# A change to a kernel

A Trainium2 kernel in raw Bass. Each change is traced through the code before it is run; then its result is given, and at the end why.

## The inputs

From the reference program:

~~~python
kernel_name = 'mk_metaformer_d4_conv_nhwc128_r4_e77193'
~~~

The reference program's inputs, by name, type and shape:

~~~text
x: float32 [2, 32, 32, 32]
L0_conv_in_proj_w: float32 [128, 32]
L0_conv_conv_w: float32 [64, 1, 3, 3]
L0_conv_conv_b: float32 [64]
L0_conv_x_proj_w: float32 [4, 40, 64]
L0_conv_dt_projs_w: float32 [4, 64, 8]
L0_conv_dt_projs_b: float32 [4, 64]
L0_conv_A_logs: float32 [256, 16]
L0_conv_Ds: float32 [256]
L0_conv_ln_w: float32 [64]
L0_conv_ln_b: float32 [64]
L0_conv_out_proj_w: float32 [32, 64]
L0_ffn_W: float32 [32, 32]
L0_ffn_V: float32 [32, 32]
L0_ffn_gamma: float32 [32]
L0_ffn_beta: float32 [32]
L1_conv_W: float32 [3, 3, 32, 32]
L1_conv_beta: float32 [3]
L1_conv_v: float32 [3]
L1_conv_bias: float32 [3]
L1_ffn_gate_w: float32 [16, 32]
L1_ffn_gate_b: float32 [16]
L1_ffn_weight1: float32 [16, 33, 128]
L1_ffn_weight2: float32 [16, 129, 32]
L2_conv_coefs: float32 [32, 32, 15]
L2_conv_bias: float32 [1, 1, 1, 32]
L2_conv_diag_bias: float32 [1, 1, 1, 32]
L2_ffn_W: float32 [32, 32]
L2_ffn_V: float32 [32, 32]
L2_ffn_gamma: float32 [32]
L2_ffn_beta: float32 [32]
L3_conv_Wq: float32 [32, 32]
L3_conv_Wk: float32 [32, 32]
L3_conv_Wv: float32 [32, 32]
L3_conv_pos1: float32 [1, 1, 2, 64, 64]
L3_conv_pos2: float32 [1, 1, 2, 16, 16]
L3_conv_pos3: float32 [1, 1, 2, 256, 256]
L3_conv_pos4: float32 [1, 1, 2, 4, 4]
L3_conv_Wo: float32 [32, 32]
L3_conv_bo: float32 [32]
L3_ffn_gate_w: float32 [16, 32]
L3_ffn_gate_b: float32 [16]
L3_ffn_weight1: float32 [16, 33, 128]
L3_ffn_weight2: float32 [16, 129, 32]
~~~

## The kernel

This version passes the check below. Parts that the changes do not touch are left out, as marked.

~~~python
import itertools
import numpy as np
import concourse.bass as bass
from concourse import mybir
from contextlib import ExitStack
F32 = mybir.dt.float32
BF16 = mybir.dt.bfloat16
I32 = mybir.dt.int32
ACT = mybir.ActivationFunctionType
ALU = mybir.AluOpType
AX_X = mybir.AxisListType.X
NB, SIDE, C = 2, 32, 32
T = SIDE * SIDE
R = NB * C
D = 64
NS = 16
WIN = 8
NW = (SIDE // WIN) ** 2
POS = WIN * WIN
L = NB * POS
RANK = 8
BANK = 512
E, HID, TOPK = 16, 128, 8
MARK = -3e38
NLEV = 5
# ... lines 26 to 43 left out
def build_program(nc, io):
    with ExitStack() as ctx:
        sig = Signals(nc, ctx)
        chain_n = {"dve": 0, "act": 0, "pool": 0}
        def sb(name, shape, dt=F32, stack=ctx):
            return stack.enter_context(nc.sbuf_tensor(name, shape, dt))
# ... lines 50 to 57 left out
        ident = sb("ident", [128, 128])
# ... lines 59 to 63 left out
        xn = xn_one[0:R]
        xn_tok = sb("xn_tok", [128, T // 128, R])
# ... lines 66 to 69 left out
        def keep_streaming(pe, dump, n):
            for _ in range(n):
                pe.matmul(dump, stream[:, 0:128], stream[:], start=True, stop=True)
# ... lines 73 to 141 left out
            def wait_out(self, eng, h=1):
                eng.wait_ge(sig["ln_out"], 2 * self.k + h + 1)
            def wait_tokens(self, eng):
                eng.wait_ge(sig["ln_scaled"], 2 * self.k + 2)
        with ExitStack() as st:
# ... lines 147 to 166 left out
            with ExitStack() as s2:
# ... lines 168 to 177 left out
                acc = sb("acc", [128, SIDE // 2, SIDE], stack=s2)
                pick_f = y_l[0:96, 0:2].rearrange("p k w d -> p (k w d)").rearrange("p (n m) -> p n m", n=NS)
                with ExitStack() as s3:
                    p_a = ps("p_a", [128, T], stack=s3)
# ... lines 182 to 185 left out
                    norm = Norm(p_a, p_b, eps6, x_tok)
# ... lines 187 to 191 left out
                    with nc.Block() as block:
                        @block.sync
                        def _(sp):
# ... lines 195 to 199 left out
                            for t, n in ((w_bc, "w_bc"), (xw, "xw"), (dtw, "dtw"), (b_dt, "b_dt"), (perm, "perm"),
                                         (skip, "skip"), (pick_f, "pick"), (w_out, "w_out"),
                                         (ln_w, "ln_w"), (ln_b, "ln_b"), (unperm, "unperm")):
                                sp.dma_start(t[:] if t is not pick_f else t, io[n]).then_inc(sig["load_scan"], 16)
                            sp.wait_ge(sig["load_scan"], 16 * 11)
# ... lines 205 to 219 left out
                        def _(pe):
# ... lines 221 to 232 left out
                            for h in range(2):
                                c = slice(h * BANK, (h + 1) * BANK)
                                norm.wait_out(pe, h)
                                pe.matmul(p_v[:, c], w_in[:, 0], xn[:, c], start=True, stop=True).then_inc(sig["xv"], 1)
# ... lines 237 to 247 left out
                        def _(dve):
# ... lines 249 to 258 left out
                            dve.scalar_tensor_tensor(acc[:], tap_rows(8, MID, MID), w_conv[:, 8:9], acc[:], ALU.mult, ALU.add).then_inc(sig["conv_lower"], 1)
# ... lines 260 to 288 left out
                with ExitStack() as s3:
                    p_t = ps("p_t", [L, NW * D], stack=s3)
                    p_w = ps("p_w", [128, 128], stack=s3)
                    p_s = ps("p_s", [128, 4, BANK], stack=s3)
                    NPAIR = NW // 2
                    with nc.Block() as block:
# ... lines 295 to 305 left out
                        def _(pe):
                            for w in range(NW):
                                for b in range(NB):
                                    rows = slice(b * D, (b + 1) * D)
# ... lines 310 to 331 left out
                        def _(dve):
# ... lines 333 to 336 left out
                            for back in range(2):
                                rows = slice(back * D, (back + 1) * D)
# ... lines 339 to 344 left out
                        def _(act):
                            act.activation(ln_one[:, 0:1], ln_one[:, 0:1], ACT.Ln, bias=1.0)
                            act.activation(ln_one[:, 1:2], ln_one[:, 1:2], ACT.Exp).then_inc(sig["ln_one"], 1)
                            for i in range(1, NPAIR, 2):
                                act.wait_ge(sig["seq_made"], i + 1)
                                copy_seq(i, act.copy).then_inc(sig["seq_copied_odd"], 1)
                with ExitStack() as s3:
# ... lines 352 to 362 left out
                    with nc.Block() as block:
# ... lines 364 to 377 left out
                        def _(act):
                            act.wait_ge(sig["ln_one"], 1)
                            for i in range(NCH):
                                k, c = cols(i)
                                act.wait_ge(sig["step_made"], i + 1)
                                act.activation(ex[:, k, c], p_d[:, i % 4], ACT.Abs, bias=b_dt[:, k:k + 1]).then_inc(sig["abs"], 1)
                                act.activation(above[:, k, c], p_d[:, i % 4], ACT.Relu, bias=b_dt[:, k:k + 1]).then_inc(sig["step_read"], 1)
                                act.wait_ge(sig["abs"], i + 1)
                                act.activation(ex[:, k, c], ex[:, k, c], ACT.Exp, scale=-1.0).then_inc(sig["exp_neg"], 1)
# ... lines 387 to 390 left out
                            for i in range(NCH):
                                k, c = cols(i)
                                act.activation(step[:, k, c], ex[:, k, c], ACT.Ln, bias=1.0).then_inc(sig["log1"], 1)
# ... lines 394 to 427 left out
                        def _(sp):
                            for i, s in enumerate(("part_hi", "part_mid", "part_lo")):
                                sp.wait_ge(sig[s], 4)
                                for k in range(2):
                                    for dst, row in ((b_parts, 0), (c_parts, 32)):
                                        sp.dma_start(dst[32 * i:32 * i + 32, k], part[i][k * R + row:k * R + row + 32]).then_inc(sig["parts_stacked"], 16)
                            sp.wait_ge(sig["parts_stacked"], 192)
            with ExitStack() as s2:
                UC = NW * L // 2
# ... lines 437 to 452 left out
                p_o = p_bb[:, 1]
# ... lines 454 to 473 left out
                with nc.Block() as block:
                    @block.tensor
                    def _(pe):
# ... lines 477 to 541 left out
                        for h in range(2):
                            pe.wait_ge(sig["y_normed"], h + 1)
                            for w in range(HW8 * h, HW8 * (h + 1)):
                                for b in range(NB):
                                    rows = slice(b * POS, (b + 1) * POS)
# ... lines 547 to 556 left out
                    def _(act):
                        def read_y(g):
                            act.wait_ge(sig["y_summed"], (g + 1) * NS)
                            act.copy(group_out(g, 0, HW8), group_in(0, HW8)).then_inc(sig["y_read"], 1)
                        def decays(u):
# ... lines 562 to 566 left out
                            src = step[:, k, c0:c0 + UC].rearrange("p (w l) -> p w l", l=L)
# ... lines 568 to 571 left out
                            act.activation(dst[:, :, 1:L], src[:, :, 1:L], ACT.Exp, scale=decay[:, k, n:n + 1]).then_inc(sig["d_a"], 1)
# ... lines 573 to 598 left out
                        def roots(h):
                            w = slice(HW8 * h, HW8 * (h + 1))
                            act.wait_ge(sig["y_sqsum"], h + 1)
                            act.activation(stat[:, 2, w], stat[:, 1, w], ACT.Sqrt, bias=eps5[:, 0:1], scale=1.0 / D).then_inc(sig["y_sd"], 1)
                        def scale_shift(h):
                            act.wait_ge(sig["y_turned"], h + 1)
                            for wy in (2 * h, 2 * h + 1):
                                src = p_img[:, 4 * wy * POS:(4 * wy + 4) * POS].rearrange("p (w y x) -> p y w x", w=4, y=WIN)
                                dst = y_img[:, WIN * wy:WIN * wy + WIN].rearrange("p y (w x) -> p y w x", w=4)
                                act.activation(dst, src, ACT.Identity, bias=ln_b[:, 0:1], scale=ln_w[:, 0:1]).then_inc(sig["y_scaled"], 1)
                        squares(0)
                        roots(0)
                        for i, w in enumerate((0, 4)):
                            act.wait_ge(sig["y_last"], i + 1)
                            act.copy(group_out(3, w, 4), group_in(w, 4)).then_inc(sig["y_last_read"], 1)
# ... lines 614 to 618 left out
                    def _(dve):
# ... lines 620 to 636 left out
                        half = lambda h: slice(HW8 * h, HW8 * (h + 1))
                        spread = lambda n, w: stat[:, n, w].rearrange("p (w a) -> p w a", a=1).broadcast_to([L, HW8, D])
                        def centre(h, src):
# ... lines 640 to 642 left out
                            dve.tensor_tensor(y_tok[:, w], src, spread(0, w), ALU.subtract).then_inc(sig["y_centred"], 1)
                        def normalise(h):
                            w = half(h)
                            dve.wait_ge(sig["y_squared"], h + 1)
                            dve.tensor_reduce(stat[:, 1, w], y_sq[:, w], AX_X, ALU.add).then_inc(sig["y_sqsum"], 1)
# ... lines 648 to 690 left out
def more(nc, io, loc):
    ctx, sig, sb, ps, chain, unchain, Norm = (loc[k] for k in ("ctx", "sig", "sb", "ps", "chain", "unchain", "Norm"))
    keep_streaming, stream = loc["keep_streaming"], loc["stream"]
    x, xn, ident, eps5, eps6, ones64, xn_tok = (loc[k] for k in ("x", "xn", "ident", "eps5", "eps6", "ones64", "xn_tok"))
    xn_one = loc["xn_one"]
    ln_sq = loc["ln_sq"]
    def halves():
        return [(h, slice(h * BANK, (h + 1) * BANK)) for h in range(2)]
    def recurrent(tag, swept, use, beside):
        per_use = {"load": 48}
        s = lambda name: sig["rec_" + name] if name not in ("state", "preact") else sig[tag + name]
        at = lambda name, n: (s(name), use * per_use.get(name, 1) + n)
        with ExitStack() as st:
# ... lines 704 to 711 left out
            with ExitStack() as s2:
                p_a = ps(tag + "p_a", [128, T], stack=s2)
# ... lines 714 to 717 left out
                norm = Norm(p_a, p_b, eps5)
                with nc.Block() as block:
                    @block.sync
                    def _(sp):
                        for t, src in ((w, io[tag + "_W"]), (v, io[tag + "_V"]), (gb, io[tag + "_gb"])):
                            sp.dma_start(t[:], src).then_inc(s("load"), 16)
                        beside.load(sp)
                        sp.wait_ge(*at("load", 48))
                    @block.tensor
                    def _(pe):
# ... lines 728 to 731 left out
                        norm.wait_out(pe, 1)
                        for h, c in halves():
                            for b in range(NB):
                                rows = slice(b * C, (b + 1) * C)
# ... lines 736 to 747 left out
                    def _(dve):
# ... lines 749 to 757 left out
                        dve.wait_ge(*at("sd", 1))
# ... lines 759 to 768 left out
                    def _(act):
                        norm.act(act)
                        act.wait_ge(*at("stats", 1))
                        act.activation(mv[hi, 4:5], mv[hi, 1:2], ACT.Sqrt, bias=eps5[hi, 0:1]).then_inc(s("sd"), 1)
# ... lines 773 to 780 left out
            with ExitStack() as s2:
                p_z = ps(tag + "p_z", [128, 2, BANK], stack=s2)
                if not swept:
# ... lines 784 to 787 left out
                    with nc.Block() as block:
                        @block.tensor
                        def _(pe):
# ... lines 791 to 806 left out
                            ns, columns = next(others)
                            for t in range(T):
# ... lines 809 to 814 left out
                                if t == BULK + 5:
                                    assert not columns
                                    others = itertools.chain(others, front.pe_bulk(pe))
                                    ns, columns = next(others, (0, 0))
                                if t > HALF + 4 and columns and goes(ns, columns):
                                    beats.append((ns, columns + 8))
                                    ns, columns = next(others, (0, 0))
                                    continue
                                if t > HALF + 4 and not columns:
                                    ns, columns = next(others, (0, 0))
# ... lines 825 to 845 left out
                else:
# ... lines 847 to 863 left out
                    with nc.Block() as block:
# ... lines 865 to 908 left out
                        def _(dve):
# ... lines 910 to 918 left out
                            dve.tensor_reduce(count[:], differ[:].rearrange("p n b -> p (n b)"), AX_X, ALU.max).then_inc(s("differ"), 1)
# ... lines 920 to 925 left out
            with nc.Block() as block:
# ... lines 927 to 935 left out
                def _(act):
                    act.activation(xn[C:R], by_batch[0:C, 1:T + 1, 1], ACT.Copy).then_inc(s("moved"), 1)
    with ExitStack() as st:
# ... lines 939 to 954 left out
        class Filter:
            def load(self, sp):
                sp.dma_start(wf[:], io["bin_w"]).then_inc(sig["load_bin"], 16)
                sp.dma_start(sc[:], io["bin_s"]).then_inc(sig["load_bin"], 16)
# ... lines 959 to 964 left out
            def dve_spread(self, dve, link, p):
                dve.wait_ge(sig["load_bin"], 32)
                dve.tensor_reduce(sm[:, 0:1], wf[:], AX_X, ALU.add).then_inc(sig["w_sum"], 1)
# ... lines 968 to 971 left out
            def act_root(self, act, p):
                act.wait_ge(sig["w_sqtotal"], 1)
                act.activation(sm[:, 3:4], p[0:R, T - 1:T], ACT.Sqrt, scale=1.0 / N_ALL).then_inc(sig["w_sd"], 1)
# ... lines 975 to 980 left out
            def dve_solve(self, dve, link, p):
# ... lines 982 to 997 left out
                for k in range(NLEV):
# ... lines 999 to 1001 left out
                    rows = row[:].rearrange("p (a b) -> p a b", a=1).broadcast_to([R, NLEV, NLEV + 1])
# ... lines 1003 to 1022 left out
        p_a = ps("b1p_a", [128, T], stack=st)
        p_b = ps("b1p_b", [128, T], stack=st)
        p_c = ps("b1p_c", [128, 2, BANK], stack=st)
        PART = BANK // 2
        norm = Norm(p_a, p_b, eps6)
# ... lines 1028 to 1030 left out
        with nc.Block() as block:
# ... lines 1032 to 1035 left out
            def _(pe):
                norm.pe(pe, 11)
                norm.wait_out(pe)
# ... lines 1039 to 1050 left out
            def _(act):
# ... lines 1052 to 1056 left out
                act.copy(further, inner).then_inc(sig["acts_further"], 1)
            @block.vector
            def _(dve):
                link = chain(dve, "dve")
                norm.dve(dve)
                norm.wait_out(dve)
                for n in range(NACT):
                    dve.tensor_scalar(sg[:, n], xn[:], shift(n), -0.5, ALU.add, ALU.add).then_inc(sig["act_in"], 1)
# ... lines 1065 to 1080 left out
    def experts(tag, use):
        per_use = {"load": 96, "logits": 4, "weights": 2, "w_turned": 2, "w_tok": 2, "pool_read": 2, "spread": 2}
        s = lambda name: sig["moe_" + name]
        at = lambda name, n: (s(name), use * per_use.get(name, 1) + n)
        G = NB * E
        NTG = T // 128
        with ExitStack() as st:
# ... lines 1088 to 1106 left out
            p_a = ps(tag + "p_a", [128, T], stack=st)
# ... lines 1108 to 1110 left out
            norm = Norm(p_a, p_b, eps5)
            p_l = p_l2[0:G].rearrange("p h n -> p (h n)")
            p_m = p_a[0:G]
            p_pool, p_e, p_r = p_a[0:R, 0:G], p_b[0:C, BANK:BANK + G], p_a[0:G, BANK:BANK + C]
            p_x = [p_l2[h * R:(h + 1) * R, h] for h in range(2)]
            PER = NTG // 2
            with nc.Block() as block:
                @block.sync
                def _(sp):
                    for t, n in ((gate, tag + "_gate"), (w1, tag + "_w1"), (w2, tag + "_w2"), (b2, tag + "_b2"), (own, "own")):
                        sp.dma_start(t[:], io[n]).then_inc(s("load"), 16)
                    sp.dma_start(pooled[3 * C:], io["own_one"]).then_inc(s("load"), 16)
                    sp.wait_ge(*at("load", 96))
# ... lines 1124 to 1127 left out
                def _(pe):
# ... lines 1129 to 1131 left out
                    for h, c in halves():
                        norm.wait_out(pe, h)
# ... lines 1134 to 1160 left out
                    pe.transpose(p_r, outs[:].rearrange("p b e -> p (b e)"), ident[0:C, 0:C]).then_inc(s("out_turned"), 1)
# ... lines 1162 to 1172 left out
                def _(act):
# ... lines 1174 to 1177 left out
                    act.activation(pr[:], p_m, ACT.Exp, bias=small[:, 0:1], accum_out=small[:, 1:2]).then_inc(s("exp"), 1)
# ... lines 1179 to 1181 left out
                    take_pooled(1, act.copy)
# ... lines 1183 to 1185 left out
                def _(dve):
                    link = chain(dve, "dve")
                    norm.dve(dve)
                    for h, c in halves():
# ... lines 1190 to 1196 left out
                    pick_out(slice(0, BANK))
                    link(dve.reciprocal(small[:, 2:3], small[:, 1:2]))
                    dve.tensor_scalar(shares[:], ident[0:G, 0:G], small[:, 2:3], None, ALU.mult).then_inc(s("weights"), 1)
                    pick_out(slice(BANK, T)).then_inc(s("weights"), 1)
# ... lines 1201 to 1205 left out
                    take_pooled(0, dve.tensor_copy)
                    dve.wait_ge(*at("expert_out", 1))
                    dve.wait_ge(*at("load", 96))
                    dve.tensor_tensor(outs[:], p_e.rearrange("p (e b) -> p b e", b=NB),
                                      b2[:].rearrange("p (a e) -> p a e", a=1).broadcast_to([C, NB, E]), ALU.add).then_inc(s("biased"), 1)
                    dve.wait_ge(*at("out_turned", 1))
                    for b in range(NB):
                        ins = dve.tensor_scalar(outb[:, b], p_r, own[:, b:b + 1], small[:, 2:3], ALU.mult, ALU.mult)
                    ins.then_inc(s("outb"), 1)
                    for h, c in halves():
                        dve.wait_ge(*at("spread", h + 1))
# ... lines 1217 to 1301 stand in the diff
        HEADS = 2
        HC = C // 4 // HEADS
        JC = NB * HEADS * HC
        NJ = NB * HEADS
        KEYS = 256
        W1, W3 = (SIDE // 8) ** 2, (SIDE // 16) ** 2
        WITHIN = {2: 0, 0: 1}
        aq = sb("aq", [128, 2, 128], stack=st)
        ak = sb("ak", [128, 2, 128], stack=st)
        aqk = sb("aqk", [128, 2, 128], stack=st)
        E3C = NB * 3 * HEADS * HC
# ... lines 1313 to 1328 left out
        vv = sb("vv", [128, 2, NTG, NJ, 32], stack=st)
# ... lines 1330 to 1332 left out
        scored = sb("scored", [128, EARLY, NJ, KEYS], stack=st)
        weights = sb("weights", [128, EARLY, 2, BANK], stack=st)
        nmx = sb("anmx", [128, NU, NJ, 2], stack=st)
# ... lines 1336 to 1369 left out
        def entries(u):
            g, t = units[u]
            for j in range(NJ):
                for n in range(1 if g == 2 else 2):
                    c = slice(0, KEYS) if g == 2 else slice(n * 128, (n + 1) * 128)
                    bias = pos3[:, t % 2, j % 2] if g == 2 else pos1[:, j % 2]
                    yield j, n, c, bias
        def score(pe, dst, u, j, n=0):
            g, t = units[u]
            rows = slice(32 * j, 32 * j + 32)
# ... lines 1380 to 1384 left out
        def score_half(pe, dst, u, j, n):
            t = units[u][1]
            rows = slice(32 * j, 32 * j + 32)
            k0 = t // 2 * KEYS + n * 128
            return pe.matmul(dst[:, n * 128:(n + 1) * 128], q[rows, 0, t * 128:(t + 1) * 128], xo[rows, 0, k0:k0 + 128], start=True, stop=True)
        def biased(dve, banks, u):
            last = 0 if units[u][0] == 2 else 1
            for j, n, c, bias in entries(u):
                if n == 0:
                    dve.wait_ge(sig["at_scores"], NJ * u + j + 1)
                ins = dve.tensor_tensor_reduce(scored[:, u % EARLY, j, c], banks[j][:, c], bias, 1.0, 3e38, ALU.add, ALU.min, nmx[:, u, j, n:n + 1])
                if n == last:
                    ins.then_inc(sig["at_max"], 1)
        def shifted(dve, u):
            dve.wait_ge(sig["at_max"], NJ * (u + 1))
# ... lines 1400 to 1411 left out
        class Front:
            @staticmethod
            def load(sp):
                loads = [(aq, "at_q"), (ak, "at_k"), (av, "at_v"), (ae1, "at_e1"), (ae3, "at_e3"), (pos1, "pos1"), (pos2, "pos2"),
                         (pos3, "pos3"), (pos4, "pos4"), (abo, "at_bo"), (ao, "at_o"), (aow, "at_ow"), (centre, "centre"), (spread_var, "spread_var")]
                for t, n in loads:
                    sp.dma_start(t if n in ("at_v", "at_e3") else t[:], io[n]).then_inc(sig["load_at"], 16)
# ... lines 1419 to 1426 left out
            def add_states(self, eng, part):
# ... lines 1428 to 1430 left out
                eng.tensor_copy(xn[C:R, c], self.by_batch[0:C, states, 1]).then_inc(sig["part_added"], 1)
                eng.tensor_tensor(x[0:C, c], x[0:C, c], self.by_batch[0:C, states, 0], ALU.add).then_inc(sig["part_added"], 1)
                eng.wait_ge(sig["part_added"], 3 * part + 1)
                eng.tensor_tensor(x[C:R, c], x[C:R, c], xn[C:R, c], ALU.add).then_inc(sig["part_added"], 1)
# ... lines 1435 to 1455 left out
            def norm(self, dve, link, part):
# ... lines 1457 to 1459 left out
                turned = by_token(self.p_tok[:, a * R:b * R])
# ... lines 1461 to 1487 left out
            def centre_old(self, pe):
                pe.wait_ge(sig["weights_in"], 2 * EARLY)
                pe.matmul(self.p_tok[:, 0:128], centre[:, 0], x[:, T - 128:T], start=True, stop=False).then_inc(sig["last_centred"], 1)
# ... lines 1491 to 1497 left out
            def norm_last(self, dve, link):
# ... lines 1499 to 1505 left out
                for g in self.ORDER[2]:
                    side = 8 if g == 0 else 16
                    rows = lambda t: t.rearrange("p (y v x) -> p v y x", v=SIDE // side, x=side)
# ... lines 1509 to 1524 left out
            def copy_queries(self, dve, part, g, src):
                a, b = self.PARTS[part]
                for r, n, dst in strips(g, q[:, WITHIN[g]], 4 * a, 4 * (b - a)):
                    rows = src[:, r * SIDE:(r + n) * SIDE].rearrange("p (v y x) -> p v y x", y=n, x=8 if g == 0 else 16)
# ... lines 1529 to 1547 left out
            def score_early(self, pe, u):
                for n in range(2):
# ... lines 1550 to 1553 left out
                    if n == 0 and 0 < u < FIRST:
                        pe.wait_ge(sig["at_max"], NJ * u)
# ... lines 1556 to 1646 left out
            def pe_bulk(self, pe):
# ... lines 1648 to 1653 left out
                pe.wait_ge(sig["at_max"], NJ * FIRST)
# ... lines 1655 to 1709 left out
            def rest(self, p_z):
                p_tok, p_back, p_q, p_e = self.p_tok, self.p_back, self.p_q, self.p_e
                p_t, p_o = p_z, p_e[:, 1]
# ... lines 1713 to 1715 left out
                RUNS = ((2, 0, 0, 8), (0, 0, 8, 12), (0, 1, 12, 16), (2, 1, 16, 24))
# ... lines 1717 to 1728 left out
                with nc.Block() as block:
                    @block.tensor
                    def _(pe):
# ... lines 1732 to 1761 left out
                        def turn_run(i):
                            pe.wait_ge(sig["at_raw"], i + 1)
                            free(f"o{i}")
                            for t in range(4):
                                last = pe.transpose(ring(f"o{i}")[:, t * 128:(t + 1) * 128], raw[:, i % 2, t * 128:(t + 1) * 128], ident[:])
                            last.then_inc(sig["ring_made"], 1)
                        def turn_run_back(i):
                            was_read(pe, f"o{i}")
                            free(f"b{i}")
                            for t in range(4):
                                last = pe.transpose(ring(f"b{i}")[0:32, t * 128:(t + 1) * 128], o_norm[:, i % 2, t], ident[:])
                            last.then_inc(sig["ring_made"], 1)
                        def mix_run(i):
                            g, half, _, _ = RUNS[i]
                            was_read(pe, f"b{i}")
                            pe.matmul(p_x[half], aow[:, WITHIN[g]], og[:, i % 2], start=(i in (0, 2)), stop=(i == 3)).then_inc(sig["at_mixed"], 1)
                        def late_scores(u):
                            for j, n in [(j, n) for j in range(NJ) for n in range(1 if units[u][0] == 2 else 2)]:
                                if n == 0 and u > EARLY:
                                    pe.wait_ge(sig["at_max"], NJ * (u - 1) + j + 1)
# ... lines 1782 to 1784 left out
                        def turn_across(name, n):
                            pe.wait_ge(sig["cross_normed"], 2 - n)
                            free(name)
                            pe.transpose(ring(name)[:, 0:128], o_tok[:, n], ident[:]).then_inc(sig["ring_made"], 1)
                        def mix_across1(half):
                            was_read(pe, "x1")
                            for w in range(8 * half, 8 * half + 8):
                                pixels = p_x[w // 8].rearrange("p (u y v x) -> p u v y x", y=8, x=8, v=4)
                                for b in range(NB):
                                    pe.matmul(pixels[b * C:(b + 1) * C, w // 4 % 2, w % 4], ao[:, 1, w * C:(w + 1) * C], o_chan[:, 1, b * 64:(b + 1) * 64],
                                              start=False, stop=False)
                        def mix_across3():
                            was_read(pe, "x3")
                            for t in range(NTG):
                                dst = p_x[t % 4 // 2].rearrange("p (y v x) -> p v y x", y=16, x=16, v=2)[:, t % 2, 8 * (t // 4):8 * (t // 4) + 8]
# ... lines 1800 to 1807 stand in the diff
                        for k, g in enumerate((0, 2)):
                            for _ in self.project(pe, 2, g, p_q[:, k], 4 + k + 1):
                                pass
                        self.last_across(pe, *self.half_pieces())
                        pe.wait_ge(sig["qk_read"], 7)
                        late_scores(7)
                        values(6)
                        values(7)
                        self.last_values(pe, p_v)
                        values(8)
                        values(9)
# ... lines 1819 to 1837 left out
                        values(17)
                        late_scores(10)
                        turn(18)
                        turn(19)
                        mix_run(1)
                        values(18)
                        values(19)
                        turn_run(2)
                        late_scores(11)
                        turn(20)
                        turn(21)
# ... lines 1849 to 1861 stand in the diff
                        mix_across1(1)
                        mix_across3()
                        mix_run(3)
                    @block.vector
                    def _(dve):
                        link = chain(dve, "dve")
                        def summed(dst, prod, nth):
                            dve.wait_ge(sig["at_prod"], nth)
                            link(dve.tensor_reduce(dst, prod, AX_X, ALU.add))
                        def scores(dst, stat, pos_, lead):
                            rows, keys = dst.shape[1], dst.shape[2]
                            folded = dst.rearrange("p r k -> p (r k)").rearrange("p (a m) -> p a m", a=lead)
                            bias = pos_.rearrange("p (a m) -> p a m", a=1).broadcast_to([128, lead, pos_.shape[1]])
                            link(dve.scalar_tensor_tensor(folded, folded, HC_SCALE, bias, ALU.mult, ALU.add))
                            link(dve.tensor_reduce(stat, dst, AX_X, ALU.max))
                            dve.tensor_tensor(dst, dst, stat.rearrange("p (r a) -> p r a", a=1).broadcast_to([128, rows, keys]),
                                              ALU.subtract).then_inc(sig["across_shifted"], 1)
                        def scores1(h):
                            n = W1 * W1
                            rows = slice(h * W1, (h + 1) * W1)
                            summed(sc1[:, rows].rearrange("p r k -> p (r k)"), prod1[:, h].rearrange("p (m c) -> p m c", c=HC), h + 1)
                            scores(sc1[:, rows], st1[:, 0, rows], pos2[:, h * n:(h + 1) * n], 1)
# ... lines 1884 to 1886 left out
                        def sums(src, stat, nth):
                            dve.wait_ge(sig["at_exp_across"], nth)
                            link(dve.tensor_reduce(stat[:, 1], src, AX_X, ALU.add))
                            link(dve.reciprocal(stat[:, 2], stat[:, 1]))
                        def finish1(h):
                            n = W1 * HC
                            rows = slice(h * W1, (h + 1) * W1)
                            sums(sc1[:, rows], st1[:, :, rows], h + 1)
                            outs = prod1[:, h, 0:n]
                            summed(outs, pv1[:, h].rearrange("p (m j) -> p m j", j=W1), 4 + h)
                            over_ = st1[:, 2, rows].rearrange("p (w a) -> p w a", a=1)
# ... lines 1898 to 1911 left out
                        def divide(i):
# ... lines 1913 to 1915 left out
                            src = ring(f"o{i}").rearrange("p (t j c) -> p t j c", t=4, c=32)
                            over = rden[:, i % 2].rearrange("p (t j a) -> p t j a", t=4, a=1)
                            link(dve.reciprocal(over, src[:, :, :, HC:HC + 1]))
                            dve.tensor_tensor(o_norm[:, i % 2, :, 0:16].rearrange("p t (j c) -> p t j c", c=HC), src[:, :, :, 0:HC],
                                              over.broadcast_to([128, 4, NJ, HC]), ALU.mult).then_inc(read_sem(f"o{i}"), 1)
# ... lines 1921 to 1949 left out
                    def _(act):
                        def early_exponentials(u):
                            act.activation(weights[:, u], weights[:, u], ACT.Exp, scale=-1.0).then_inc(sig["at_exp"], 1)
                        def exponentials(u):
                            for j, n, c, _ in entries(u):
                                act.wait_ge(sig["at_max"], NJ * u + j + 1)
# ... lines 1956 to 1958 left out
                        def late_weights(s):
# ... lines 1960 to 1962 left out
                            if u in BY_ACT:
                                act.copy(weights[:, u % EARLY, n], ring(f"s{s}")).then_inc(read_sem(f"s{s}"), 1)
                            else:
                                act.activation(weights[:, u % EARLY, n], ring(f"s{s}"), ACT.Exp, scale=-1.0).then_inc(read_sem(f"s{s}"), 1)
                        def raw_copy(i):
# ... lines 1968 to 1970 left out
                            act.copy(raw[:, i % 2], p_o).then_inc(sig["at_raw"], 1)
                        def copy_run(i):
                            g, half, _, _ = RUNS[i]
# ... lines 1974 to 1977 left out
                            src = ring(f"b{i}")[0:32].rearrange("p (u v y x) -> p u v y x", v=SIDE // side, y=side, x=side)
# ... lines 1979 to 1985 left out
                        def copy_across_out(name, n):
                            made(act, name)
                            act.copy(o_chan[:, n], ring(name)[:, 0:128]).then_inc(read_sem(name), 1)
# ... lines 1989 to 2049 left out
    with ExitStack() as st:
        o_tok = sb("o_tok", [128, T // 128, NB, C], stack=st)
        p_o = ps("fp_o", [128, T // 128 * R], stack=st)
        with nc.Block() as block:
# ... lines 2054 to 2059 left out
            def _(dve):
                dve.wait_ge(sig["out_turned"], 1)
                dve.tensor_copy(o_tok[:].rearrange("p j b c -> p (j b c)"), p_o[:]).then_inc(sig["out_tok"], 1)
            @block.sync
            def _(sp):
                sp.wait_ge(sig["out_tok"], 1)
                for b in range(NB):
                    sp.dma_start(io["out"][b].rearrange("(j p) c -> p j c", p=128), o_tok[:, :, b, :]).then_inc(sig["stored"], 16)
                sp.wait_ge(sig["stored"], 32)
def scan_orders():
# ... lines 2070 to 2081 left out
    along = np.argsort(np.array([curve(WIN, i, j) for j in range(WIN) for i in range(WIN)]))
    rows = [(b, int(q)) for q in along for b in range(NB)]
# ... lines 2084 to 2123 left out
    return np.concatenate([v, v], axis=0)
# ... lines 2125 to 2130 left out
def pack(i):
# ... lines 2132 to 2139 left out
    w_bc = np.zeros((2, D, 2, 2, 2, NS), np.float32)
# ... lines 2141 to 2144 left out
    a["w_bc"] = w_bc.reshape(2 * D, 2, 4 * NS)
    a["xw"] = xp[:, :RANK].transpose(1, 0, 2)
    a["dtw"] = i[p + "dt_projs_w"].transpose(2, 0, 1)
    a["b_dt"] = i[p + "dt_projs_b"].reshape(2, 2, D).transpose(0, 2, 1).reshape(128, 2)
    a["a_log"] = i[p + "A_logs"].reshape(2, 2, D, NS).transpose(0, 2, 1, 3).reshape(128, 2, NS)
    a["skip"] = np.broadcast_to(i[p + "Ds"].reshape(1, 4, D), (L, 4, D))
    a["w_out"] = two(i[p + "out_proj_w"].T)
    a["ln_w"] = twice(i[p + "ln_w"].reshape(D, 1))
    a["ln_b"] = twice(i[p + "ln_b"].reshape(D, 1))
    for l in ("L0", "L2"):
        a[l + "_W"] = twice(i[l + "_ffn_W"].T)
        v = np.zeros((2 * C, 128), np.float32)
        v[:C, :C] = i[l + "_ffn_V"].T
        v[C:, :C] = np.eye(C, dtype=np.float32)
        a[l + "_V"] = v
        gb = np.zeros((2 * C, 2), np.float32)
        gb[C:, 0] = i[l + "_ffn_gamma"]
        gb[C:, 1] = i[l + "_ffn_beta"]
        a[l + "_gb"] = gb
    a["bin_w"] = twice(i["L1_conv_W"].transpose(2, 0, 1, 3).reshape(C, 9 * C))
    a["bin_s"] = column(np.concatenate([i["L1_conv_beta"], i["L1_conv_v"], i["L1_conv_bias"]]), R)
    for l in ("L1", "L3"):
        a[l + "_gate"] = np.concatenate([two(i[l + "_ffn_gate_w"].T), np.tile(i[l + "_ffn_gate_b"].reshape(1, E), (1, NB))])
        w = i[l + "_ffn_weight1"]
        o = np.zeros((3 * C + 3, 6, HID), np.float32)
        for e in range(E):
            o[e % 3 * C:(e % 3 + 1) * C, e // 3] = w[e, :C]
            o[3 * C + e % 3, e // 3] = w[e, C]
        a[l + "_w1"] = o
        a[l + "_w2"] = i[l + "_ffn_weight2"][:, :HID].transpose(1, 0, 2)
# ... lines 2175 to 2180 stand in the diff
    ok = np.zeros((2, 2, 32, 2, 2, 2, C), np.float32)
    for b in range(2):
        oq[b, :, :4, :, b, 0] = w["q"][:, [2, 0]].transpose(2, 3, 1, 0)
        for h in range(2):
            ok[b, h, :4, :, b, h] = w["k"][:, [2, 0], h].transpose(2, 1, 0)
    a["at_q"] = oq.reshape(128, 2, 128)
    a["at_k"] = ok.reshape(128, 2, 128)
    o = np.zeros((2, C, 2, 2, 8), np.float32)
    e1 = np.zeros((2, C, 2, 3, 8), np.float32)
    for b in range(2):
        o[b, :, :, b] = w["v"][:, [2, 0]].reshape(C, 2, 8)
        for t, n in enumerate("qkv"):
            e1[b, :, b, t] = w[n][:, 1].reshape(C, 8)
    a["at_v"] = every_other(o.reshape(2 * C, 2, 16))
    a["at_e1"] = every_other(e1.reshape(2 * C, 2, 24))
    e3 = np.zeros((2, C, 2, 3, 8), np.float32)
    for b in range(2):
        for t, n in enumerate("qkv"):
            e3[b, :, b, t] = w[n][:, 3].reshape(C, 8)
    a["at_e3"] = every_other(e3.reshape(2 * C, 48))
    wo = i["L3_conv_Wo"].reshape(4, 8, C)
    o = np.zeros((2, 128, 512), np.float32)
# ... lines 2203 to 2208 left out
    o = np.zeros((32, 2, 2, C), np.float32)
    for b in range(2):
        for n, g in enumerate((2, 0)):
            o[b * 8:(b + 1) * 8, n, b] = wo[g]
    a["at_ow"] = o.reshape(32, 2, 2 * C)
    a["at_bo"] = twice(i["L3_conv_bo"].reshape(C, 1))
    pos = i["L3_conv_pos1"].reshape(2, 64, 64)
    o = np.full((128, 2, 128), MASKED, np.float32)
# ... lines 2217 to 2223 left out
def kernel(**inputs):
# ... lines 2225 to 2228 left out
    io = {n: nc.dram_tensor(f"in_{n}", a.shape, mybir.dt.from_np(a.dtype), kind="ExternalInput").ap()
          for n, a in arrays.items()}
    io["out"] = nc.dram_tensor("out_x", (NB, T, C), F32, kind="ExternalOutput").ap()
# ... lines 2232 to 2234 left out
~~~

## The check

Each version is built for the chip and then run in the instruction-level simulator with its race detector on. The run must end, and the outputs must be finite and agree with the reference within bounds. A version can fail by a data race, a semaphore race, a deadlock, NaN or inf, wrong values, a read of memory that it has not written, or a refusal by the build. The simulator fills memory that was never written with NaN and refuses most reads of bytes that still belong to an earlier tile.

## Change 1, to the kernel above

~~~diff
--- before.py
+++ after.py
@@ -1217,85 +1217,84 @@
                         dve.tensor_tensor(x[:, c], x[:, c], p_x[h], ALU.add)
                     unchain(link, "dve")
     experts("L1", 0)
+    NSUM = 3 * SIDE + 2
     with ExitStack() as st:
         ew = sb("ew", [R, NBASIS, R], stack=st)
         eb = sb("eb", [R, 2], stack=st)
-        sr = sb("sr", [R, SIDE], stack=st)
-        scl = sb("scl", [R, SIDE], stack=st)
-        dg = sb("dg", [R, SIDE], stack=st)
-        tot = sb("tot", [R, 2], stack=st)
+        esum = sb("esum", [128, T // 128, NSUM], stack=st)
+        sums = sb("sums", [R, NSUM], stack=st)
+        sr, scl, dg = (sums[:, k * SIDE:(k + 1) * SIDE] for k in range(3))
+        sd, sa = (sums[:, 3 * SIDE + k:3 * SIDE + k + 1].broadcast_to([R, SIDE]) for k in range(2))
         rc = sb("rc", [R, 3, SIDE], stack=st)
-        acc = sb("eacc", [R, SIDE, SIDE], stack=st)
-        low = sb("elow", [R, SIDE, SIDE], stack=st)
+        low = sb("elow", [R, T], stack=st)
         p_a = ps("e2p_a", [128, T], stack=st)
         p_b = ps("e2p_b", [128, T], stack=st)
         p_c = ps("e2p_c", [128, 2, BANK], stack=st)
         p_r = ps("e2p_r", [128, 2, BANK], stack=st)
+        p_s = p_a[0:R, 0:NSUM]
         norm = Norm(p_a, p_b, eps6)
-        xi = xn[:].rearrange("p (i j) -> p i j", j=SIDE)
         with nc.Block() as block:
             @block.sync
             def _(sp):
                 sp.dma_start(ew[:], io["eq_w"]).then_inc(sig["load_eq"], 16)
                 sp.dma_start(eb[:], io["eq_b"]).then_inc(sig["load_eq"], 16)
-                sp.wait_ge(sig["load_eq"], 32)
+                sp.dma_start(esum[:], io["eq_sum"]).then_inc(sig["load_eq"], 16)
+                sp.wait_ge(sig["load_eq"], 48)
             @block.tensor
             def _(pe):
                 norm.pe(pe, 6)
-                pe.wait_ge(sig["load_eq"], 32)
-                norm.wait_out(pe)
+                pe.wait_ge(sig["load_eq"], 48)
+                for j in range(T // 128):
+                    last = pe.matmul(p_s, xn_tok[:, j], esum[:, j], start=(j == 0), stop=(j == T // 128 - 1))
+                last.then_inc(sig["eq_sums"], 1)
                 turned = xn[:].rearrange("p (i j) -> p j i", j=SIDE)
                 half = lambda h: (p_c[h * R:(h + 1) * R, h], 16 * h)
+                norm.wait_out(pe)
                 for h, c in halves():
                     pe.matmul(half(h)[0], ew[:, 9], xn[:, c], start=True, stop=False)
+                pe.wait_ge(sig["eq_sums"], 2)
+                bias = lambda k: eb[:, k:k + 1].broadcast_to([R, SIDE])
+                along = [(ew[:, 8], sr), (ew[:, 7], scl), (ew[:, 11], dg), (ew[:, 13], sd), (ew[:, 14], sa), (ident[0:R, 0:R], bias(0))]
+                diagonal = [(ew[:, 2], sr), (ew[:, 3], scl), (ew[:, 0], dg), (ew[:, 1], sd), (ew[:, 4], sa), (ident[0:R, 0:R], bias(1))]
+                down = [(ew[:, 5], scl), (ew[:, 6], sr), (ew[:, 12], dg)]
+                for n in range(6):
+                    for rows, terms in ((slice(0, R), along), (slice(R, 2 * R), diagonal)):
+                        k, what = terms[n]
+                        pe.matmul(p_r[rows, 0, 0:SIDE], k, what, start=(n == 0), stop=(n == 5))
+                for n, (k, what) in enumerate(down):
+                    last = pe.matmul(p_r[0:R, 0, SIDE:2 * SIDE], k, what, start=(n == 0), stop=(n == 2))
+                last.then_inc(sig["eq_lines"], 1)
                 for h in range(2):
-                    last = pe.matmul(half(h)[0], ew[:, 10], turned[:, 16 * h:16 * h + 16], start=False, stop=True)
-                last.then_inc(sig["eq_full"], 1)
-                pe.wait_ge(sig["eq_sums"], 1)
-                sd = tot[:, 0:1].broadcast_to([R, SIDE])
-                sa = tot[:, 1:2].broadcast_to([R, SIDE])
-                along = [(8, sr[:]), (7, scl[:]), (11, dg[:]), (13, sd), (14, sa)]
-                down = [(5, scl[:]), (6, sr[:]), (12, dg[:])]
-                diagonal = [(2, sr[:]), (3, scl[:]), (0, dg[:]), (1, sd), (4, sa)]
-                for n in range(5):
-                    for rows, terms in ((slice(0, R), along), (slice(R, 2 * R), diagonal)):
-                        k, src = terms[n]
-                        last = pe.matmul(p_r[rows, 0, 0:SIDE], ew[:, k], src, start=(n == 0), stop=(n == 4))
-                last.then_inc(sig["eq_lines"], 1)
-                for n, (k, src) in enumerate(down):
-                    last = pe.matmul(p_r[0:R, 1, 0:SIDE], ew[:, k], src, start=(n == 0), stop=(n == 2))
-                last.then_inc(sig["eq_lines"], 1)
-                keep_streaming(pe, norm.dump, 17)
+                    pe.matmul(half(h)[0], ew[:, 10], turned[:, 16 * h:16 * h + 16], start=False, stop=False)
+                keep_streaming(pe, norm.dump, 2)
+                pe.wait_ge(sig["eq_lines"], 3)
+                rows_of = lambda h: rc[:, 0, 16 * h:16 * h + 16].rearrange("p (i a) -> p i a", a=1).broadcast_to([R, 16, SIDE])
+                columns = rc[:, 1].rearrange("p (a j) -> p a j", a=1).broadcast_to([R, 16, SIDE])
+                for h in range(2):
+                    pe.matmul(half(h)[0][:, 16 * h:16 * h + 15 * (SIDE + 1) + 1:SIDE + 1], ident[0:R, 0:R], rc[:, 2, 16 * h:16 * h + 16], start=False, stop=False)
+                for h in range(2):
+                    pe.matmul(half(h)[0], ident[0:R, 0:R], rows_of(h), start=False, stop=False)
+                for h in range(2):
+                    pe.matmul(half(h)[0], ident[0:R, 0:R], columns, start=False, stop=True).then_inc(sig["eq_full"], 1)
+                keep_streaming(pe, norm.dump, 12)
             @block.scalar
             def _(act):
                 norm.act(act)
+                act.wait_ge(sig["eq_lines"], 1)
+                act.copy(rc[:, 2], p_r[R:2 * R, 0, 0:SIDE]).then_inc(sig["eq_lines"], 1)
             @block.vector
             def _(dve):
                 link = chain(dve, "dve")
                 norm.dve(dve)
-                norm.wait_out(dve)
-                dve.tensor_reduce(scl[:], xn[:].rearrange("p (i j) -> p j i", j=SIDE), AX_X, ALU.add)
-                link(dve.tensor_reduce(sr[:], xi, AX_X, ALU.add))
-                link(dve.tensor_copy(dg[:], xn[:, 0:T:SIDE + 1]))
-                link(dve.tensor_reduce(tot[:, 0:1], dg[:], AX_X, ALU.add))
-                dve.tensor_reduce(tot[:, 1:2], sr[:], AX_X, ALU.add).then_inc(sig["eq_sums"], 1)
+                dve.wait_ge(sig["eq_sums"], 1)
+                dve.tensor_copy(sums[:], p_s).then_inc(sig["eq_sums"], 1)
                 dve.wait_ge(sig["eq_lines"], 1)
-                dve.wait_ge(sig["load_eq"], 32)
-                link(dve.tensor_scalar(rc[:, 0], p_r[0:R, 0, 0:SIDE], eb[:, 0:1], None, ALU.add))
-                dve.wait_ge(sig["eq_full"], 1)
-                along = rc[:, 0].rearrange("p (i a) -> p i a", a=1).broadcast_to([R, SIDE, SIDE])
-                down = rc[:, 1].rearrange("p (a j) -> p a j", a=1).broadcast_to([R, SIDE, SIDE])
-                for h in range(2):
-                    i = slice(16 * h, 16 * h + 16)
-                    dve.tensor_tensor(acc[:, i], p_c[h * R:(h + 1) * R, h].rearrange("p (i j) -> p i j", j=SIDE), along[:, i], ALU.add)
-                link(dve.tensor_scalar(rc[:, 2], p_r[R:2 * R, 0, 0:SIDE], eb[:, 1:2], None, ALU.add))
-                dve.wait_ge(sig["eq_lines"], 2)
-                link(dve.tensor_copy(rc[:, 1], p_r[0:R, 1, 0:SIDE]))
-                link(dve.tensor_tensor(acc[:], acc[:], down, ALU.add))
-                diag = acc[:].rearrange("p i j -> p (i j)")[:, 0:T:SIDE + 1]
-                link(dve.tensor_tensor(diag, diag, rc[:, 2], ALU.add))
-                link(dve.scalar_tensor_tensor(low[:], acc[:], 0.01, acc[:], ALU.mult, ALU.max))
-                dve.tensor_tensor(x[:], x[:], low[:].rearrange("p i j -> p (i j)"), ALU.add)
+                dve.tensor_copy(rc[:, 0:2].rearrange("p k j -> p (k j)"), p_r[0:R, 0, 0:2 * SIDE]).then_inc(sig["eq_lines"], 1)
+                for h, c in halves():
+                    dve.wait_ge(sig["eq_full"], h + 1)
+                    out = p_c[h * R:(h + 1) * R, h]
+                    link(dve.scalar_tensor_tensor(low[:, c], out, 0.01, out, ALU.mult, ALU.max))
+                    dve.tensor_tensor(x[:, c], x[:, c], low[:, c], ALU.add)
                 unchain(link, "dve")
     with ExitStack() as st:
         NTG = T // 128
@@ -1800,8 +1799,9 @@
                                 last = pe.matmul(dst, ao[:, 0, t * R:(t + 1) * R], o_chan[:, 0], start=False, stop=(t == 5))
                             last.then_inc(sig["at_mixed"], 1)
                         self.centre_new(pe)
+                        keep_streaming(pe, p_o, 4)
                         self.sum_squares(pe)
-                        keep_streaming(pe, p_o, 1)
+                        keep_streaming(pe, p_o, 2)
                         for s in range(6):
                             values(s)
                             keep_streaming(pe, p_q[:, 1], 2)
@@ -1849,13 +1849,18 @@
                         turn_run_back(2)
                         values(20)
                         values(21)
+                        pe.wait_ge(sig["at_max"], NJ * 12)
+                        keep_streaming(pe, self.p_tok[:], 5)
                         mix_run(2)
                         turn(22)
                         turn(23)
+                        keep_streaming(pe, self.p_tok[:], 2)
                         values(22)
                         values(23)
+                        keep_streaming(pe, self.p_tok[:], 2)
                         turn_across("x1", 1)
                         turn_run(3)
+                        keep_streaming(pe, self.p_tok[:], 1)
                         mix_across1(0)
                         turn_across("x3", 0)
                         turn_run_back(3)
@@ -2175,6 +2180,11 @@
         a[l + "_b2"] = i[l + "_ffn_weight2"][:, HID].T
     cf = i["L2_conv_coefs"]
     a["eq_w"] = two(cf.transpose(0, 2, 1))
+    i_of, j_of = np.divmod(np.arange(T).reshape(T // 128, 128).T, SIDE)
+    line = np.arange(SIDE)
+    on = (i_of == j_of)[:, :, None]
+    a["eq_sum"] = np.concatenate([i_of[:, :, None] == line, j_of[:, :, None] == line, on & (i_of[:, :, None] == line),
+                                  on, np.ones((128, T // 128, 1), bool)], axis=2).astype(np.float32)
     a["eq_b"] = twice(np.stack([i["L2_conv_bias"].reshape(C), i["L2_conv_diag_bias"].reshape(C)], axis=1))
     w = {n: i["L3_conv_W" + n].reshape(C, 4, 2, 4) for n in "qkv"}
     oq = np.zeros((2, 2, 32, 2, 2, 2, C), np.float32)
~~~

### Trace

1. The hunks, in order.
 - L2 mixer, buffers: `sr`, `scl`, `dg` and `tot` become slices of `sums` [64, 98]; `esum` [128, 8, 98] is added; `acc` goes; `low` becomes [64, 1024]; `p_s = p_a[0:R, 0:98]`.
 - L2 sync: a third load, so `load_eq` ends at 48.
 - L2 PE: line sums by matmul; biases, diagonal, rows and columns are added in PSUM; `down` moves from bank 1 to bank 0 of `p_r`, columns 32:64.
 - L2 ACT and DVE: two copies out of `p_r`, then a leaky maximum read straight from `p_c`.
 - Attention: `keep_streaming` on `p_o` (4 and 2), then on `self.p_tok` (5, 2, 2, 1) after a wait for `at_max` at `NJ * 12`.
 - `pack`: adds `a["eq_sum"]`.

2. Loads. Three DMAs add 16 each, and PE waits for 48, the full total. `ew`, `eb` and `esum` are now read only by PE, so DVE's dropped `load_eq` wait protected only its old `eb` reads. A full count means that all the data landed, so these operands are complete.

3. Token indexing. `np.arange(1024).reshape(8, 128).T` makes entry [p, j] equal j*128+p. At p=0, j=0 the pair is (0,0); at p=5, j=4 the token is 517, pair (16,5); at p=127, j=7 it is 1023, pair (31,31). The widths are 32+32+32+1+1 = 98 = `NSUM`. The columns give row sum, column sum, diagonal, diagonal sum and total, matching the slices 0:32, 32:64, 64:96, 96 and 97. `xn_tok[:, j]` is [128, 64] and `esum[:, j]` is [128, 98], so the product is [64, 98], 392 bytes of one bank. `start` falls on j=0 and `stop` on j=7.

4. Does PE read `xn_tok` before it is normalised? There is no explicit `wait_tokens(pe)` in front of the sums. `norm.pe(pe, 6)` stands there, and its body is left out. The output in channel layout comes through PE after `ln_scaled`, judging by the `Norm` interface, but the waits themselves are not printed. The same block decides whether `p_a` is free of its readers. Nothing printed shows either being violated.

5. `eq_sums`. PE's eighth matmul makes it 1; DVE waits for 1, copies `p_s` to `sums` and makes it 2; PE waits for 2 before using `sr`. DVE's increment cannot satisfy its own earlier wait. Between the sums and that wait PE writes `p_c` only, so DVE's read of `p_a` bank 0 meets no PE write. Later dumps come after `eq_sums` is 2, wherever `norm.dump` lies.

6. `wait_out`. It is removed from DVE, which read `xn` before; DVE no longer reads `xn`. PE still calls it before `ew[:, 9]` reads `xn[:, c]`, with the default h=1 covering both halves. `turned` is read later on the same queue.

7. Accumulation in `p_r`. For n=0..5, `along` writes partitions 0:64 and `diagonal` 64:128 in bank 0, columns 0:32. Each starts once, and the two use different quadrants, so neither start clears the other's bits. `down` then starts in bank 0 on partitions 0:64, columns 32:64. The Trainium skill's PSUM page says that a start clears bits and not data over the bank and quadrants; `along` ended at n=5 and gets no further addition, so its values stay.

8. `eq_lines`. The last `down` matmul makes it 1, and matmuls complete in order, so all of `p_r` is finished. ACT and DVE both wait for 1, and each adds 1 only afterwards; PE waits for 3. Whichever copy finishes first gives 2, and only both give 3. No wait can pass on a mixed smaller count.

9. Can the two copies collide? ACT reads `p_r[64:128, 0, 0:32]` while DVE reads `p_r[0:64, 0, 0:64]`: one bank, quadrants 2-3 against 0-1. The Trainium skill's PSUM page records different quadrants of one bank as running clean. The destinations are `rc[:, 2]` against `rc[:, 0:2]`, which are disjoint. DVE's source is 64 columns for a [2, 32] destination, row bias first and column term second, as `rows_of` and `columns` use them.

10. Accumulation in `p_c`. `half(0)` is partitions 0:64 of bank 0 and `half(1)` is 64:128 of bank 1. `ew[:, 9]` starts all 512 columns; every later write has `start=False`. The diagonal slice for h=0 is 0:496:33, elements 0, 33, ..., 495. For h=1 it is 16:512:33, elements 16, ..., 511. Local row r holds column 16h+r, at 32r+16h+r, so both agree and hold 16 elements. The row and column operands are [64, 16, 32], 512 values. Bits on those columns are set, so each adds.

11. `eq_full`. PE adds 1 after `half(0)` and 1 after `half(1)`. DVE waits for 1, then 2. During its h=0 read PE may write bank 1, while DVE reads bank 0. The streams that follow go to `norm.dump`, not `p_c`.

12. New operand form: `scalar_tensor_tensor(low[:, c], out, 0.01, out, ...)`, where `out` is in PSUM twice. The Trainium skill's PSUM page warns that a VectorE instruction takes at most one tensor input from PSUM, and that the second otherwise reads as zeros with no error. On the chip this would give max(0.01v, 0), so v=1 would give 0.01 instead of 1. The old code read `acc` from SBUF. The question is whether the builder refuses this, or the simulator models the zeros. The page reports silent behaviour of the chip, and no printed line shows a builder check. It stays an open risk of wrong values or a refusal.

13. `low[:, c]` is linked before the `x` addition reads it, and the halves are disjoint columns. All `x` reads by the norm's transposes precede this data.

14. Attention streams. The `p_o` dumps move around `centre_new` and `sum_squares` on the same PE queue, with `p_o` already a dump target there. The `at_max` wait asks for 4*12 = 48, reached when units 0 to 11 are reduced. `late_scores(11)` is issued earlier, and the values of unit 11 are needed for `turn(22)` just after, so the wait asks for nothing that only a later PE instruction provides. The other readers of `p_tok` lie partly in left-out lines; the printed one, the norm, belongs to an earlier phase.

15. Weighing. Semaphore counts, bank use, bits and indices close. The riskiest new access is the double PSUM input of step 12; for it no line closes the chip's rule, and only the silence of that rule in build and run leaves the check passable. The next is the `p_s` write to `p_a`, which rests on the waits inside `norm.pe`. The forecast is a pass, with wrong values or a refusal from step 12 as the main alternative.

Verdict before the run: it passes the check (chance of passing: 64 in 100).

### Result

The version was refused by the build.

~~~text
AssertionError: scalar_tensor_tensor: in0 and in1 cannot both be in PSUM; an instruction reads at most one non-scalar input from PSUM (copy one to SBUF first)
  line 2242, in kernel: build_program(nc, io)
  line 690, in build_program: more(nc, io, locals())
  line 1285, in more: @block.vector
  line 1296, in _: link(dve.scalar_tensor_tensor(low[:, c], out, 0.01, out, ALU.mult, ALU.max))
~~~

## Trying a fix

Step 12 found this fault: at line 1296 `out`, a slice of `p_c`, is both `in0` and `in1`, so the build refuses the two PSUM inputs. The repair is the copy to SBUF that the message names; `low[:, c]` can hold it, so no new buffer is needed.

~~~diff
--- before.py
+++ after.py
@@ -1294,5 +1294,6 @@
                     dve.wait_ge(sig["eq_full"], h + 1)
                     out = p_c[h * R:(h + 1) * R, h]
-                    link(dve.scalar_tensor_tensor(low[:, c], out, 0.01, out, ALU.mult, ALU.max))
+                    link(dve.tensor_copy(low[:, c], out))
+                    link(dve.scalar_tensor_tensor(low[:, c], low[:, c], 0.01, low[:, c], ALU.mult, ALU.max))
                     dve.tensor_tensor(x[:, c], x[:, c], low[:, c], ALU.add)
                 unchain(link, "dve")
~~~

The copy reads one PSUM operand, and the maximum then reads only SBUF, element for element in place. `link` orders copy, maximum and addition, and no tile is added. The copy for h=1 moves partitions 64:128 to 0:64, as the old `tensor_tensor` into `acc` did. The build refused the version and nothing was run, so the new `self.p_tok` streams and the write of `p_s` into `p_a` are untested; they carry most of the remaining risk. Chance of passing: 80 in 100.

The patched version passed the check.

The run confirms that removing the double PSUM read lets the version build, and that the whole change passes the check; the patched version was not run on a chip. The patch cures the fault. It gives up the direct maximum from `p_c` and adds one DVE copy per half. Keeping `out` as the first input beside `low[:, c]` was another form. The attention streams and the `p_s` write passed, but no run tested them alone.

## Why change 1 failed

The deciding rule is that a VectorE instruction takes at most one tensor input from PSUM, and the same slice in both positions counts as two. The page that step 12 names gives this limit, and this build enforces it. Before the change the leaky maximum took `acc[:]` twice, and `acc` was in SBUF.

On a chip. The build refuses this version, so no program exists and nothing reaches a chip.

The trace in hindsight. Step 12 found the line and quoted the rule, but then wrote that "no printed line shows a builder check" and left it open. Step 15 turned that into a forecast of a pass, on the assumption that neither build nor run would enforce the rule. The printed code settled the breach: `out` is a slice of `p_c`, made by `ps(...)`, and stands in both tensor positions. The check counts both a refusal by the build and wrong values as failures, and zeros in place of the second input would have given wrong values. No reading of the rule led to a correct result.

Step 14 is slightly off: `at_max` at 48 was tied to `turn(22)` without a printed line that links them. The code that steps 4 and 14 left open stands unchanged in the patched version, which passed.

To carry over. When a change removes an SBUF intermediate and lets a VectorE instruction read PSUM directly, check the memory of each tensor input: two from PSUM, even the same slice twice, break a rule that this build enforces.
